# A change to a kernel

A Trainium2 kernel in raw Bass. Each change is traced through the code before it is run; then its result is given, and at the end why.

## The inputs

The reference program's inputs, by name, type and shape:

~~~text
L0_attn_x: float32 [16, 256, 128]
L0_attn_Wq: float32 [128, 128]
L0_attn_bq: float32 [128]
L0_attn_Wk: float32 [128, 128]
L0_attn_bk: float32 [128]
L0_attn_Wv: float32 [128, 128]
L0_attn_bv: float32 [128]
L0_attn_Wo: float32 [128, 128]
L0_attn_bo: float32 [128]
L0_ffn_wqkv: float32 [2, 128, 1536]
L0_ffn_q_scale: float32 [2, 64]
L0_ffn_k_scale: float32 [2, 64]
L0_ffn_wo: float32 [2, 512, 128]
L0_ffn_ln_g: float32 [2, 128]
L0_ffn_ln_b: float32 [2, 128]
L0_ffn_w1: float32 [2, 128, 682]
L0_ffn_b1: float32 [2, 682]
L0_ffn_w2: float32 [2, 341, 128]
L0_ffn_b2: float32 [2, 128]
~~~

## The kernel

This version passes the check below. Parts that the changes do not touch are left out, as marked.

~~~python
from contextlib import ExitStack
import numpy as np
import concourse.bass as bass
from concourse import mybir
F32 = mybir.dt.float32
F32R = mybir.dt.float32r
BF16 = mybir.dt.bfloat16
ALU = mybir.AluOpType
ACT = mybir.ActivationFunctionType
AX = mybir.AxisListType.X
# ... lines 11 to 17 stand in the diff
INNER = LOCAL_HEADS * LOCAL_D
HID = int(C * 4 * 2 / 3)
FULL_HEADS, FULL_D = 16, 8
PAD_D = 32
CHUNKS = INNER // P
HALF = C // 2
HID_ROWS = [min(P, HID - P * n) for n in range((HID + P - 1) // P)]
HC = len(HID_ROWS)
EPS = 1e-5
NORM_FLOOR = 1e-12
MASKED = -1e30
LOCAL_KEY0 = P - WINDOW
LOCAL_COLS = P + T - LOCAL_KEY0
# ... lines 31 to 37 stand in the diff
QKV_LAYER = {"enter": 0, "mid": 1, "from_full": 0}
def heads_of(phase):
# ... lines 40 to 111 stand in the diff
        "S": {"scores_ready": 1, "max_ready": 1, "probs_ready": 1},
        "N": {"vector_step": 1, "probs_scaled": 1},
        "T": {"probs_turned": 1, "turned_copied": 1},
# ... lines 115 to 122 stand in the diff
        "WOF": {"state_ready": 1},
        "XADD": {"x_ready": 1},
        "STATE": {"state_set": 1},
        "SPLIT": {"vector_step": 1, "split_ready": 1},
        "Q": {"squares_ready": 1, "squares_summed": 1, "rope_parts": 1, "vector_step": 1, "pool_step": 2, "rope_ready": 1},
        "VAL": {"values_ready": 1},
        "VALF": {"values_ready": 1},
        "R": {"qk_ready": 1},
        "QF": {"qk_ready": 1},
    }[kind].copy()
# ... lines 133 to 148 stand in the diff
    return {step: n for n, step in enumerate(x for x in ORDER if x[0] in kinds)}
HEAD_NO = numbered({"S"})
DENSE_NO = numbered(DENSE)
ROPE_NO = numbered({"Q"})
HEAD_AT = {n: step for step, n in HEAD_NO.items()}
V_BEFORE = {}
# ... lines 155 to 171 stand in the diff
            return ctx.enter_context(nc.sbuf_tensor(name, shape, dt))
        def psum(name):
# ... lines 174 to 184 stand in the diff
        w1_lo = sb("w1_lo", [P, LAYERS, 2 * HID], F32R)
        wf_hi = sb("wf_hi", [P, 3, FULL_HEADS * PAD_D], F32R)
        wf_lo = sb("wf_lo", [P, 3, FULL_HEADS * PAD_D], F32R)
        wo = sb("wo", [P, LAYERS, CHUNKS, C])
        w2 = sb("w2", [P, LAYERS, HC, C])
        wof = sb("wof", [P, CHUNKS, C])
        lng = sb("lng", [P, LAYERS])
        lnb = sb("lnb", [P, LAYERS])
        b1 = sb("b1", [P, LAYERS, 2 * HC])
        b1f = sb("b1f", [P, LAYERS, 2 * HC])
# ... lines 195 to 243 stand in the diff
        w_loaded = sem("w_loaded")
        f_loaded = sem("f_loaded")
        x_loaded = [sem(f"x_loaded{s}") for s in range(STREAMS)]
        stored = [sem(f"stored{s}") for s in range(STREAMS)]
# ... lines 248 to 252 left out
        sems = {name: sem(name) for name in TOTAL}
        def need(eng, i, name, step, back=0):
            eng.wait_ge(sems[name], i * TOTAL[name] + (NTH[name][step] - back))
        block = ctx.enter_context(nc.Block())
# ... lines 257 to 263 stand in the diff
            at = P * (n % HC) + (HID if n >= HC else 0)
            return at, HID_ROWS[n % HC]
        @block.sync
        def _(sp):
            def load_x(n, s):
                sp.dma_start(x_in[s][:], x_dram[n, s]).then_inc(x_loaded[s], 16)
# ... lines 270 to 272 left out
            def load(dst, src):
                sp.dma_start(dst, src).then_inc(w_loaded, 16)
                return 1
            with nc.allow_non_contiguous_dma(reason="bias columns, once"):
# ... lines 277 to 283 stand in the diff
                for m, w in enumerate(("L0_attn_Wq", "L0_attn_Wk", "L0_attn_Wv")):
                    n += load(stagef[:, m], a[w])
                for l in range(LAYERS):
# ... lines 287 to 297 left out
                sp.wait_ge(pads_cleared, 1)
                m = 0
                for j in range(P // PAD_D):
                    rows = slice(PAD_D * j, PAD_D * j + FULL_D)
                    for b, name in enumerate(("L0_attn_bq", "L0_attn_bk", "L0_attn_bv")):
                        sp.dma_start(biasf[rows, b, :], a[name].rearrange("(c j d) -> j d c", j=4, d=FULL_D)[j]).then_inc(f_loaded, 16)
                        m += 1
                    sp.dma_start(wof[rows], a["L0_attn_Wo"].rearrange("(c j d) n -> j d c n", j=4, d=FULL_D)[j]).then_inc(f_loaded, 16)
                    m += 1
# ... lines 307 to 313 stand in the diff
                    load_x(i + 1, s)
                for s in range(STREAMS):
                    store(i, s)
# ... lines 317 to 323 stand in the diff
            nc.gpsimd.memset(biasf[:], 0.0)
            nc.gpsimd.memset(wof[:], 0.0).then_inc(pads_cleared, 1)
            nc.gpsimd.memset(ident[:], 0.0)
# ... lines 327 to 330 left out
            nc.gpsimd.memset(probs_local[:], 0.0).then_inc(cleared, 1)
            pool.wait_ge(cleared, 1)
            n = 1
            def select(t, base, step, chan, op, fill):
                nonlocal n
                nc.gpsimd.affine_select(out=t, in_=t, compare_op=op, fill=fill, base=base,
                                        pattern=[[step, t.shape[1]]], channel_multiplier=chan).then_inc(cleared, 1)
# ... lines 338 to 347 left out
            assert n == 1 + N_SELECTS
            def norm_scale(i, step):
                s = step[1]
# ... lines 351 to 363 stand in the diff
                                        roped_raw[:, u].rearrange("p (h d) -> p h d", d=LOCAL_D),
# ... lines 365 to 389 stand in the diff
            def copy_turned(i, step):
                g = head_no(step)
                need(act, i, "probs_turned", step)
# ... lines 393 to 396 left out
                nc.scalar.activation(turned[:, g % TURNED, 0:cols], ps_turned[g % 2][:, 0:cols],
                                     ACT.Copy).then_inc(sems["turned_copied"], 1)
            def copy_heads(i, step):
                s, ph, n = step[1:]
                need(act, i, "heads_summed", step)
                if is_full(ph):
                    c = n // 2
                    nc.scalar.activation(o_t[s][:, c], ps_heads[:, 0:T], ACT.Identity,
                                         bias=biasf[:, 2, c:c + 1]).then_inc(sems["heads_copied"], 1)
                else:
                    nc.scalar.activation(o_t[s][:, n], ps_heads[:, 0:T], ACT.Copy).then_inc(sems["heads_copied"], 1)
            def dense(i, step):
# ... lines 409 to 411 left out
                if kind == "STATE":
                    nc.scalar.activation(state[s][0:HALF, 0:T], bank[0:HALF, 0:T], ACT.Copy)
                    nc.scalar.activation(state[s][HALF:C, 1:T + 1], bank[HALF:C, 0:T], ACT.Copy).then_inc(sems["state_set"], 1)
                if kind == "LNT":
# ... lines 416 to 424 stand in the diff
                    dst = (q_t if n % 2 == 0 else k_t)[s]
                    nc.scalar.activation(dst[:, :, P * (n // 2):P * (n // 2 + 1)],
                                         bank[:].rearrange("p (c q) -> p c q", c=CHUNKS), ACT.Copy).then_inc(sems["qk_ready"], 1)
                if kind == "QF":
                    dst, scale = ((q_t, FULL_SCALE), (k_t, 1.0))[n // 2]
                    for m in range(2):
                        c = 2 * (n % 2) + m
                        last = nc.scalar.activation(dst[s][:, c], bank[:, T * m:T * (m + 1)], ACT.Identity,
                                                    bias=biasf[:, n // 2, c:c + 1], scale=scale)
# ... lines 434 to 451 stand in the diff
        def _(dve):
            links = [0]
            def link(ins):
                links[0] += 1
# ... lines 456 to 463 stand in the diff
            for l in range(LAYERS):
                nc.vector.tensor_copy(wqkv_hi[:, l], stage[:, l])
                nc.vector.tensor_scalar(scaled1[:, l], stage1[:, l], lng[:, l:l + 1], None, ALU.mult)
# ... lines 467 to 482 left out
            for l in range(LAYERS):
                for m in range(2 * HC):
                    rows = w1_cols(m)[1]
                    nc.vector.tensor_tensor(b1f[0:rows, l, m:m + 1], b1[0:rows, l, m:m + 1],
                                            ps_heads[0:rows, 2 * HC * l + m:2 * HC * l + m + 1], ALU.add)
            dve.wait_ge(f_loaded, 16 * N_FLOADS)
            nc.vector.tensor_scalar(biasf[:, 0], biasf[:, 0], FULL_SCALE, None, ALU.mult).then_inc(weights_ready, 1)
# ... lines 490 to 503 stand in the diff
                need(dve, i, "vector_step", step)
                nc.vector.tensor_scalar(probs[:, u, 0:P], probs[:, u, 0:P], prob_inv[:, u, 0:1], None, ALU.mult)
                nc.vector.tensor_scalar(probs[:, u, at:P + T], probs[:, u, at:P + T], prob_inv[:, u, 1:2], None,
                                        ALU.mult).then_inc(sems["probs_scaled"], 1)
            def layer_norm(i, step, source):
                s = step[1]
                for t in range(TILES):
                    last = nc.vector.bn_stats(bn[s][:, t], source[t])
                last.then_inc(sems["vector_step"], 1)
                need(dve, i, "vector_step", step, 1)
                nc.vector.memset(var_eps[s][:], 0.0)
                for t in range(TILES):
                    last = nc.vector.bn_aggr(mean_var[s][:, t], bn[s][:, t])
# ... lines 517 to 523 stand in the diff
                last.then_inc(sems["normed"], 1)
            def add_to_state(s, bank, dst, bias):
                for rows, at in ((slice(0, HALF), 0), (slice(HALF, C), 1)):
# ... lines 527 to 530 left out
                    else:
                        last = nc.vector.scalar_tensor_tensor(out=new, in0=bank[rows, 0:T], scalar=bias[rows], in1=old,
                                                              op0=ALU.add, op1=ALU.add)
                last.then_inc(sems["state_ready"], 1)
            def dense(i, step):
                kind, s, ph, n = step
                bank = ps_dense[DENSE_NO[step] % DENSE_BANKS] if kind in DENSE else None
# ... lines 538 to 548 stand in the diff
                    else:
                        need(dve, i, "state_ready", last_step({"W2"}, step))
                    nc.vector.tensor_copy(h_hi[s][:], state[s][:, 0:T]).then_inc(sems["vector_step"], 1)
                    need(dve, i, "vector_step", step)
                    nc.vector.tensor_tensor(h_lo[s][:], state[s][:, 0:T], h_hi[s][:].bitcast(F32),
                                            ALU.subtract).then_inc(sems["split_ready"], 1)
                elif kind == "LNT":
                    need(dve, i, "high_ready", step)
                    nc.vector.tensor_tensor(h_lo[s][:], bank[:, 0:T], h_hi[s][:].bitcast(F32),
                                            ALU.subtract).then_inc(sems["split_ready"], 1)
                elif kind == "Q":
# ... lines 560 to 568 stand in the diff
                                            bank[:].rearrange("p (h d) -> p h d", d=LOCAL_D),
                                            table[:, 0, m:m + 1].to_broadcast([P, LOCAL_HEADS, LOCAL_D]), ALU.mult)
                    need(dve, i, "vector_step", step)
                    nc.vector.tensor_scalar(sums_floor[:, u], sums[:, u], NORM_FLOOR * NORM_FLOOR, None,
                                            ALU.max).then_inc(sems["squares_summed"], 1)
                    hd = LOCAL_D // 2
                    for half in range(2):
                        dst, src = hd * half, hd * (1 - half)
                        last = nc.vector.tensor_tensor(
                            part_sin[:, u].rearrange("p (h d) -> p h d", d=LOCAL_D)[:, :, dst:dst + hd],
                            bank[:].rearrange("p (h d) -> p h d", d=LOCAL_D)[:, :, src:src + hd],
                            table[:, 1, m:m + 1, dst:dst + hd].to_broadcast([P, LOCAL_HEADS, hd]), ALU.mult)
                    last.then_inc(sems["rope_parts"], 1)
# ... lines 582 to 589 stand in the diff
                    if kind == "WO":
                        add_to_state(s, bank, None, None)
                    if kind == "LNH":
                        layer_norm(i, step, [bank[:, P * t:P * (t + 1)] for t in range(TILES)])
                    if kind == "W2":
                        l = DENSE_LAYER[what]
                        add_to_state(s, bank, y_t[s] if l == LAYERS - 1 else None, b2[:, l:l + 1])
# ... lines 597 to 616 stand in the diff
            pe.wait_ge(w_loaded, 16 * N_WLOADS)
            for l in range(LAYERS):
                for m in range(2 * HC):
                    at, rows = w1_cols(m)
                    last = nc.tensor.matmul(ps_heads[0:rows, 2 * HC * l + m:2 * HC * l + m + 1], stage1[:, l, at:at + rows],
                                            lnb[:, l:l + 1], start=True, stop=True)
            last.then_inc(fold_summed, 1)
            pe.wait_ge(weights_ready, 1)
            pe.wait_ge(cleared, 1 + N_SELECTS)
            def split_matmul(dst, hi, lo, w_hi, w_lo, moving_weights):
                for n, (h, w) in enumerate(((hi, w_hi), (lo, w_hi), (hi, w_lo))):
                    lhs, rhs = (h, w) if moving_weights else (w, h)
                    last = nc.tensor.matmul(dst, lhs, rhs, start=(n == 0), stop=(n == 2))
                return last
# ... lines 631 to 641 stand in the diff
                else:
                    cols, mask, per, rows, key0 = LOCAL_COLS, mask_local, 2, LOCAL_D, LOCAL_KEY0
                    at = LOCAL_D * (h % per)
                q, k = q_t[s][at:at + rows, h // per], k_t[s][at:at + rows, h // per]
                for part, tok, keys in ((slice(0, P), slice(0, P), slice(0, P)), (slice(P, cols), slice(P, T), slice(key0, T))):
                    nc.tensor.matmul(bank[:, part], ident_b[:], mask[:, part], start=True, stop=False)
                    last = nc.tensor.matmul(bank[:, part], q[:, tok], k[:, keys], start=False, stop=True)
# ... lines 649 to 655 stand in the diff
                if is_full(step[2]):
                    for n in range(3):
                        last = nc.tensor.transpose(bank[:, P * n:P * (n + 1)], probs_full[:, u, P * n:P * (n + 1)], ident[:])
# ... lines 659 to 662 left out
                last.then_inc(sems["probs_turned"], 1)
            def values(i, step):
# ... lines 665 to 682 left out
                last.then_inc(sems["heads_summed"], 1)
            def dense(i, step):
                kind, s, ph, n = step
                what = PHASES[ph][1]
                no = DENSE_NO[step]
# ... lines 688 to 693 stand in the diff
                    w = wof if kind == "WOF" else wo[:, DENSE_LAYER[what]]
                    for c in range(CHUNKS):
                        last = nc.tensor.matmul(bank[:, 0:T], w[:, c], o_t[s][:, c], start=(c == 0), stop=(c == CHUNKS - 1))
                if kind == "LNH":
                    need(pe, i, "state_ready", last_step({"WO"}, step))
# ... lines 699 to 705 stand in the diff
                    need(pe, i, "state_ready", last_step({"W2", "WOF"}, step))
                    for t in range(TILES):
                        last = nc.tensor.transpose(bank[:, P * t:P * (t + 1)], y_t[s][:, P * t:P * (t + 1)], ident[:])
# ... lines 709 to 711 left out
                if kind == "W1":
                    l = DENSE_LAYER[what]
                    for m, at0 in ((HC + n, 0), (n, T)):
                        at, rows = w1_cols(m)
                        last = split_matmul(bank[0:rows, at0:at0 + T], hi[:], lo[:], w1_hi[:, l, at:at + rows],
                                            w1_lo[:, l, at:at + rows], False)
                if kind == "W2":
# ... lines 719 to 725 stand in the diff
                    tok, cols = slice(P * t, P * (t + 1)), slice(INNER * m, INNER * (m + 1))
                    last = split_matmul(bank[:], hi[:, tok], lo[:, tok], wqkv_hi[:, l, cols], wqkv_lo[:, l, cols], True)
                if kind == "VALF":
                    tok = slice(P * n, P * (n + 1))
                    last = split_matmul(bank[:], hi[:, tok], lo[:, tok], wf_hi[:, 2], wf_lo[:, 2], True)
                if kind == "QF":
                    for m in range(2):
                        c = 2 * (n % 2) + m
                        cols = slice(P * c, P * (c + 1))
                        last = split_matmul(bank[:, T * m:T * (m + 1)], hi[:], lo[:], wf_hi[:, n // 2, cols],
# ... lines 736 to 742 stand in the diff
            with pe.Fori(0, ITERS) as i:
                for step in ORDER:
                    if step[0] == "S":
# ... lines 746 to 783 left out
~~~

## The check

Each version is built for the chip and then run in the instruction-level simulator with its race detector on. The run must end, and the outputs must be finite and agree with the reference within bounds. A version can fail by a data race, a semaphore race, a deadlock, NaN or inf, wrong values, a read of memory that it has not written, or a refusal by the build. The simulator fills memory that was never written with NaN and refuses most reads of bytes that still belong to an earlier tile.

## Change 1, to the kernel above

~~~diff
--- before.py
+++ after.py
@@ -11,7 +11,7 @@
 P = 128
 SEQS, T, C = 16, 256, 128
 TILES = T // P
-STREAMS = 2
+STREAMS = 4
 LAYERS = 2
 LOCAL_HEADS, LOCAL_D = 8, 64
 WINDOW = 64
@@ -31,7 +31,10 @@
 FULL_COLS = P + T
 FULL_SCALE = float(np.float32(1.0) / np.sqrt(np.float32(FULL_D)))
 DENSE_BANKS = 3
-TURNED = 4
+SCORE_BANKS = 2
+PROBS = 4
+TURNED = 6
+ROPES = 2
 PHASES = [("D", "enter"), ("A", 0), ("D", "mid"), ("A", 1), ("D", "to_full"), ("A", "full"),
           ("D", "from_full"), ("A", 0), ("D", "mid"), ("A", 1), ("D", "leave")]
 DENSE_LAYER = {"mid": 0, "to_full": 1, "leave": 1}
@@ -40,72 +43,108 @@
     return FULL_HEADS if PHASES[phase][1] == "full" else LOCAL_HEADS
 def is_full(phase):
     return PHASES[phase][1] == "full"
-def head_steps(s, ph):
-    n = heads_of(ph)
-    rounds = []
-    for k in range(n + 3):
-        r = []
-        if k < n:
-            r.append(("S", s, ph, k))
-        if k >= 3 and k % 2 == 1 and k - 2 < n + 1:
-            r.append(("V", s, ph, (k - 3) // 2))
-        if 1 <= k <= n:
-            r.append(("N", s, ph, k - 1))
-            r.append(("T", s, ph, k - 1))
-        if r:
-            rounds.append(r)
-    return rounds
-def dense_steps(s, ph):
+DEPTH = 2
+def dense_parts(s, ph):
     what = PHASES[ph][1]
-    st = []
+    front, back = [], []
     if what == "enter":
-        st += [("COPY", s, ph, 0)]
+        front += [("COPY", s, ph, 0)]
     if what in DENSE_LAYER:
-        st += [("WO", s, ph, 0), ("LNH", s, ph, 0), ("LNT", s, ph, 0)]
-        st += [("W1", s, ph, n) for n in range(HC)] + [("W2", s, ph, 0)]
+        front += [("WO", s, ph, 0), ("LNH", s, ph, 0), ("NORM", s, ph, 0), ("LNT", s, ph, 0)]
+        front += [("W1", s, ph, n) for n in range(HC)] + [("W2", s, ph, 0)]
     if what == "from_full":
-        st += [("WOF", s, ph, 0)]
+        front += [("WOF", s, ph, 0)]
     if what in ("to_full", "from_full", "leave"):
-        st += [("XADD", s, ph, 0)]
+        front += [("XADD", s, ph, 0)]
     if what in ("enter", "to_full", "from_full"):
-        st += [("LNX", s, ph, 0)]
+        front += [("LNX", s, ph, 0), ("NORM", s, ph, 1)]
     if what in ("enter", "from_full"):
-        st += [("STATE", s, ph, 0)]
+        front += [("STATE", s, ph, 0)]
     if what in QKV_LAYER:
-        st += [("SPLIT", s, ph, 0)]
-        st += [("Q", s, ph, 0), ("Q", s, ph, 1), ("VAL", s, ph, 0), ("Q", s, ph, 2), ("R", s, ph, 0),
-               ("Q", s, ph, 3), ("R", s, ph, 1), ("VAL", s, ph, 1), ("R", s, ph, 2), ("R", s, ph, 3)]
+        front += [("SPLIT", s, ph, 0)]
+        back += [("Q", s, ph, 0), ("Q", s, ph, 1), ("VAL", s, ph, 0), ("Q", s, ph, 2), ("R", s, ph, 0),
+                 ("Q", s, ph, 3), ("R", s, ph, 1), ("VAL", s, ph, 1), ("R", s, ph, 2), ("R", s, ph, 3)]
     if what == "to_full":
-        st += [("LNT", s, ph, 1)] + [("QF", s, ph, n) for n in range(4)]
-        st += [("VALF", s, ph, n) for n in range(TILES)]
-    return st
+        front += [("LNT", s, ph, 1)]
+        back += [("QF", s, ph, n) for n in range(4)] + [("VALF", s, ph, n) for n in range(TILES)]
+    return front, back
+SPAN = {"WO": 1.7, "LNH": 1.2, "NORM": 1.6, "LNT": 1.6, "W1": 0.0, "W2": 5.0, "WOF": 1.7, "XADD": 1.5,
+        "LNX": 0.5, "STATE": 1.5, "SPLIT": 0.8, "Q": 2.4, "VAL": 0.6, "R": 0.5, "QF": 0.7, "VALF": 0.7, "COPY": 0.5}
 def schedule():
-    order = []
-    for slot in range(len(PHASES) + STREAMS - 1):
-        heads, dense = [], []
-        for s in range(STREAMS):
-            ph = slot - s
-            if 0 <= ph < len(PHASES):
-                if PHASES[ph][0] == "A":
-                    heads += head_steps(s, ph)
-                else:
-                    dense += dense_steps(s, ph)
-        done = 0
-        for n, r in enumerate(heads):
-            upto = len(dense) * (n + 1) // len(heads)
-            order.append(r[0])
-            part = dense[done:upto]
-            done = upto
-            order += part[:1]
-            order += r[1:]
-            order += part[1:]
-        order += dense[done:]
-    return order
+    turns = [(s, ph) for ph in range(1, len(PHASES), 2) for s in range(STREAMS)]
+    first = [0]
+    for _, ph in turns:
+        first.append(first[-1] + heads_of(ph))
+    first += [first[-1] + LOCAL_HEADS * n for n in (1, 2, 3)]
+    placed = []
+    for (s, ph), r in zip(turns, first):
+        for h in range(heads_of(ph)):
+            placed += [(r + h, ("S", s, ph, h)), (r + h + 0.01, ("N", s, ph, h)), (r + h + DEPTH + 0.4, ("T", s, ph, h))]
+            if h % 2 == 1:
+                placed.append((r + h + DEPTH + 1.7, ("V", s, ph, h // 2)))
+    def spread(steps, start, end):
+        total = sum(SPAN[x[0]] for x in steps)
+        at = 0.0
+        for x in steps:
+            at += SPAN[x[0]]
+            placed.append((start + (end - start) * at / total, x))
+    for s in range(STREAMS):
+        for ph in range(0, len(PHASES), 2):
+            front, back = dense_parts(s, ph)
+            if ph == 0:
+                end = first[s] - 1
+                mid, start = end - LOCAL_HEADS, end - 2 * LOCAL_HEADS
+            else:
+                start, mid, end = (first[turns.index((s, ph - 1)) + n] + DEPTH + 2 for n in (1, 2, 3))
+            spread(front, start, mid - 0.1)
+            spread(back, mid, end - 0.1)
+    placed.sort(key=lambda x: x[0])
+    return [x[1] for x in placed]
+DENSE = {"WO", "LNH", "LNT", "W1", "W2", "WOF", "XADD", "STATE", "Q", "VAL", "R", "QF", "VALF"}
 ORDER = schedule()
 assert len(set(ORDER)) == len(ORDER)
-DENSE = {"WO", "LNH", "LNT", "W1", "W2", "WOF", "XADD", "STATE", "Q", "VAL", "R", "QF", "VALF"}
+def last_step(kinds, step):
+    here = ORDER.index(step)
+    for x in reversed(ORDER[:here]):
+        if x[0] in kinds and x[1] == step[1]:
+            return x
+    raise ValueError(step)
 def group_done(step):
     return not is_full(step[2]) or step[3] % 2 == 1
+LASTS = {"S": 0.75, "T": 0.33, "V": 0.5, "WO": 1.8, "W1": 0.64, "W2": 1.3, "WOF": 1.7, "LNH": 0.2, "LNT": 0.2, "XADD": 0.2,
+         "STATE": 0.2, "Q": 0.64, "VAL": 0.64, "VALF": 0.64, "QF": 0.64, "R": 0.43}
+AFTER = {"LNH": ({"WO"}, 1.0), "NORM": ({"LNH", "LNX"}, 1.6), "LNT": ({"NORM"}, 1.2), "STATE": ({"NORM"}, 1.2),
+         "W1": ({"LNT"}, 1.2), "W2": ({"W1"}, 4.5), "XADD": ({"W2", "WOF"}, 1.1), "LNX": ({"XADD", "COPY"}, 0.6),
+         "SPLIT": ({"W2", "STATE"}, 1.2), "Q": ({"SPLIT"}, 0.9), "VAL": ({"SPLIT"}, 0.9), "QF": ({"LNT"}, 1.2),
+         "WO": ({"V"}, 0.8), "WOF": ({"V"}, 0.8)}
+ACT_LAG = {"S": 1.0, "T": 0.2, "V": 0.2, "STATE": 0.2, "LNT": 0.1, "Q": 0.2, "VAL": 0.3, "VALF": 0.3, "R": 0.2, "QF": 0.2,
+           "W1": 0.3}
+DVE_LAG = {"S": 0.1, "N": 0.0, "COPY": 0.0, "WO": 0.2, "LNH": 0.2, "LNX": 0.0, "NORM": 0.0, "LNT": 0.6, "W1": 3.0,
+           "W2": 0.2, "WOF": 0.2, "XADD": 0.2, "SPLIT": 0.0, "Q": 1.2}
+POOL_LAG = {"LNH": 0.0, "LNX": 0.0, "Q": 1.0}
+def planned():
+    at, now = {}, 0.0
+    for step in ORDER:
+        kind, s, ph, n = step
+        start = now
+        if kind in ("N", "T", "R"):
+            before, wait = {"N": ("S", 2.2), "T": ("S", 3.2), "R": ("Q", 5.0)}[kind]
+            start = max(now, at[(before, s, ph, n)] + wait)
+        elif kind == "V":
+            start = max(now, at[("T", s, ph, 2 * n + 1)] + 0.7)
+        elif kind in AFTER:
+            before = last_step(AFTER[kind][0], step)
+            start = max(now, at[before] + AFTER[kind][1])
+        at[step] = start + LASTS.get(kind, 0.0)
+        if kind in LASTS:
+            now = at[step]
+    for step in ORDER:
+        if step[0] == "W1":
+            at[step] = at[step[:3] + (HC - 1,)]
+    return at
+AT = planned()
+def in_turn(lag):
+    return sorted((x for x in ORDER if x[0] in lag), key=lambda x: AT[x] + lag[x[0]])
 def emits(step):
     kind = step[0]
     out = {
@@ -115,8 +154,9 @@
         "V": {"heads_summed": 1, "heads_copied": int(kind == "V" and group_done(step))},
         "COPY": {"x_taken": 1},
         "WO": {"state_ready": 1},
-        "LNH": {"vector_step": 2, "var_ready": 1, "rstd_ready": 1, "normed": 1},
-        "LNX": {"vector_step": 2, "var_ready": 1, "rstd_ready": 1, "normed": 1},
+        "LNH": {"vector_step": 2, "var_ready": 1, "rstd_ready": 1},
+        "LNX": {"vector_step": 2, "var_ready": 1, "rstd_ready": 1},
+        "NORM": {"normed": 1},
         "LNT": {"high_ready": 1, "split_ready": 1},
         "W1": {"gelu_ready": 1, "hidden_ready": 1},
         "W2": {"state_ready": 1},
@@ -133,16 +173,27 @@
     if kind in DENSE:
         out["bank_filled"] = 1
     return out
-RELEASES = {"WO": "state_ready", "LNH": "normed", "LNT": "split_ready", "W1": "hidden_ready",
+RELEASES = {"WO": "state_ready", "NORM": "normed", "LNT": "split_ready", "W1": "hidden_ready",
             "W2": "state_ready", "WOF": "state_ready", "XADD": "x_ready", "STATE": "state_set",
             "Q": "rope_parts", "VAL": "values_ready", "VALF": "values_ready", "R": "qk_ready",
             "QF": "qk_ready"}
+ACT_ORDER = [x for x in in_turn(ACT_LAG) if x[0] != "V" or group_done(x)]
+DVE_ORDER = in_turn(DVE_LAG)
+POOL_ORDER = in_turn(POOL_LAG)
+ORDERS = ((ORDER, ("scores_ready", "probs_turned", "heads_summed", "bank_filled")),
+          (ACT_ORDER, ("probs_ready", "turned_copied", "heads_copied", "state_set", "high_ready", "squares_ready",
+                       "values_ready", "qk_ready", "gelu_ready")),
+          (DVE_ORDER, ("max_ready", "vector_step", "probs_scaled", "x_taken", "state_ready", "var_ready", "normed",
+                       "split_ready", "hidden_ready", "x_ready", "squares_summed", "rope_parts")),
+          (POOL_ORDER, ("rstd_ready", "pool_step", "rope_ready")))
 def tally():
     total, nth = {}, {}
-    for step in ORDER:
-        for name, n in emits(step).items():
-            total[name] = total.get(name, 0) + n
-            nth.setdefault(name, {})[step] = total[name]
+    for order, names in ORDERS:
+        for step in order:
+            for name, n in emits(step).items():
+                if name in names and n:
+                    total[name] = total.get(name, 0) + n
+                    nth.setdefault(name, {})[step] = total[name]
     return total, nth
 TOTAL, NTH = tally()
 def numbered(kinds):
@@ -155,17 +206,11 @@
 for _step in ORDER:
     if _step[0] == "V":
         V_BEFORE[_step] = next((x for x in reversed(ORDER[:ORDER.index(_step)]) if x[0] == "V" and group_done(x)), None)
-LAST = [x for x in ORDER if x[0] == "XADD"][-1]
+LAST = [x for x in DVE_ORDER if x[0] == "XADD"][-1]
 DENSE_AT = {n: step for step, n in DENSE_NO.items()}
 ROPE_AT = {n: step for step, n in ROPE_NO.items()}
 def head_no(step):
     return HEAD_NO[("S",) + step[1:]]
-def last_step(kinds, step):
-    here = ORDER.index(step)
-    for x in reversed(ORDER[:here]):
-        if x[0] in kinds and x[1] == step[1]:
-            return x
-    raise ValueError(step)
 def macaron(nc: bass.Bass, a, out):
     with ExitStack() as ctx:
         def sb(name, shape, dt=F32):
@@ -174,11 +219,6 @@
             return ctx.enter_context(nc.psum_tensor(name, [P, 512], F32))
         def sem(name):
             return ctx.enter_context(nc.semaphore(name))
-        stage = sb("stage", [P, LAYERS, 3 * INNER])
-        stage1 = sb("stage1", [P, LAYERS, 2 * HID])
-        scaled1 = sb("scaled1", [P, LAYERS, 2 * HID])
-        stagef = sb("stagef", [P, 3, C])
-        padded = sb("padded", [P, 3, FULL_HEADS, PAD_D])
         wqkv_hi = sb("wqkv_hi", [P, LAYERS, 3 * INNER], F32R)
         wqkv_lo = sb("wqkv_lo", [P, LAYERS, 3 * INNER], F32R)
         w1_hi = sb("w1_hi", [P, LAYERS, 2 * HID], F32R)
@@ -195,49 +235,56 @@
         b2 = sb("b2", [P, LAYERS])
         bof = sb("bof", [P, 1])
         biasf = sb("biasf", [P, 3, CHUNKS])
-        rope_in = sb("rope_in", [P, TILES, 2, 2, LOCAL_D])
-        qk_scale = sb("qk_scale", [P, 2, LAYERS, LOCAL_D])
         rope = sb("rope", [P, LAYERS, TILES, 2, 2, LOCAL_D])
         ident = sb("ident", [P, P])
         ident_b = sb("ident_b", [P, P], BF16)
         mask_local = sb("mask_local", [P, LOCAL_COLS], BF16)
         mask_full = sb("mask_full", [P, FULL_COLS], BF16)
         neg_half = sb("neg_half", [P, LOCAL_HEADS])
+        neg_max = sb("neg_max", [P, PROBS, TILES])
+        prob_sum = sb("prob_sum", [P, PROBS, TILES])
+        prob_inv = sb("prob_inv", [P, PROBS, TILES])
+        probs_local = sb("probs_local", [P, PROBS, P + T])
         def per_stream(name, shape, dt=F32):
             return [sb(f"{name}{s}", shape, dt) for s in range(STREAMS)]
         x_in = per_stream("x_in", [P, TILES, C])
         x_sb = per_stream("x_sb", [P, TILES, C])
-        x_out = per_stream("x_out", [P, TILES, C])
         state = per_stream("state", [P, T + 1])
         y_t = per_stream("y_t", [P, T])
-        h_hi = per_stream("h_hi", [P, T], F32R)
-        h_lo = per_stream("h_lo", [P, T], F32R)
+        with ExitStack() as setup:
+            def staged(name, shape):
+                return setup.enter_context(nc.sbuf_tensor(name, shape, F32))
+            stage = staged("stage", [P, LAYERS, 3 * INNER])
+            stage1 = staged("stage1", [P, LAYERS, 2 * HID])
+            scaled1 = staged("scaled1", [P, LAYERS, 2 * HID])
+            stagef = staged("stagef", [P, 3, C])
+            padded = staged("padded", [P, 3, FULL_HEADS, PAD_D])
+            rope_in = staged("rope_in", [P, TILES, 2, 2, LOCAL_D])
+            qk_scale = staged("qk_scale", [P, 2, LAYERS, LOCAL_D])
         normal = per_stream("normal", [P, TILES, C])
         bn = per_stream("bn", [P, TILES, 6])
         mean_var = per_stream("mean_var", [P, TILES, 2])
         var_eps = per_stream("var_eps", [P, TILES])
         rstd = per_stream("rstd", [P, TILES])
         q_t = per_stream("q_t", [P, CHUNKS, T])
+        o_t = q_t
         k_t = per_stream("k_t", [P, CHUNKS, T])
         val = per_stream("val", [P, TILES, INNER])
-        o_t = per_stream("o_t", [P, CHUNKS, T])
-        gelu = per_stream("gelu", [P, HC, T])
-        hidden = per_stream("hidden", [P, HC, T])
-        squares = sb("squares", [P, 2, INNER])
-        sums = sb("sums", [P, 2, LOCAL_HEADS])
-        sums_floor = sb("sums_floor", [P, 2, LOCAL_HEADS])
-        rnorm = sb("rnorm", [P, 2, LOCAL_HEADS])
-        part_cos = sb("part_cos", [P, 2, INNER])
-        part_sin = sb("part_sin", [P, 2, INNER])
-        roped_raw = sb("roped_raw", [P, 2, INNER])
-        roped = sb("roped", [P, 2, INNER])
-        neg_max = sb("neg_max", [P, 2, TILES])
-        prob_sum = sb("prob_sum", [P, 2, TILES])
-        prob_inv = sb("prob_inv", [P, 2, TILES])
-        probs_local = sb("probs_local", [P, 2, P + T])
-        probs_full = sb("probs_full", [P, 2, P + T])
+        h_hi = [sb(f"h_hi{n}", [P, T], F32R) for n in range(2)] * (STREAMS // 2)
+        h_lo = [sb(f"h_lo{n}", [P, T], F32R) for n in range(2)] * (STREAMS // 2)
+        gelu = sb("gelu", [P, HC, T])
+        hidden = sb("hidden", [P, HC, T])
+        squares = sb("squares", [P, ROPES, INNER])
+        sums = sb("sums", [P, ROPES, LOCAL_HEADS])
+        sums_floor = sb("sums_floor", [P, ROPES, LOCAL_HEADS])
+        rnorm = sb("rnorm", [P, ROPES, LOCAL_HEADS])
+        part_cos = sb("part_cos", [P, ROPES, INNER])
+        part_sin = sb("part_sin", [P, ROPES, INNER])
+        roped_raw = part_cos
+        roped = sb("roped", [P, ROPES, INNER])
+        probs_full = sb("probs_full", [P, PROBS, P + T])
         turned = sb("turned", [P, TURNED, P + T])
-        ps_scores = [psum(f"ps_scores{n}") for n in range(2)]
+        ps_scores = [psum(f"ps_scores{n}") for n in range(SCORE_BANKS)]
         ps_turned = [psum(f"ps_turned{n}") for n in range(2)]
         ps_heads = psum("ps_heads")
         ps_dense = [psum(f"ps_dense{n}") for n in range(DENSE_BANKS)]
@@ -257,7 +304,7 @@
         x_dram = a["L0_attn_x"].rearrange("(n s) (t p) c -> n s p t c", s=STREAMS, p=P)
         out_dram = out.rearrange("(n s) (t p) c -> n s p t c", s=STREAMS, p=P)
         ITERS = SEQS // STREAMS
-        N_WLOADS = 1 + 2 * LAYERS + 3 + LAYERS * (3 + 2 * HC) + 4
+        N_WLOADS = 3 + 2 * LAYERS + 3 + LAYERS * (3 + 2 * HC) + 4
         N_FLOADS = 4 * P // PAD_D
         N_SELECTS = 8
         def w1_cols(n):
@@ -277,7 +324,7 @@
                 n += load(rope_in[:], a["rope"].rearrange("(t p) a b d -> p t a b d", p=P))
                 for m, name in enumerate(("L0_ffn_q_scale", "L0_ffn_k_scale")):
                     src = a[name].rearrange("(o l) d -> o l d", o=1).to_broadcast([P, LAYERS, LOCAL_D])
-                    sp.dma_start(qk_scale[:, m], src).then_inc(stored[m], 16)
+                    n += load(qk_scale[:, m], src)
                 for l in range(LAYERS):
                     n += load(stage[:, l], a["L0_ffn_wqkv"][l])
                     n += load(stage1[:, l], a["L0_ffn_w1"][l])
@@ -307,7 +354,7 @@
                 assert m == N_FLOADS
             def store(i, s):
                 need(sp, i, "x_ready", ("XADD", s, len(PHASES) - 1, 0))
-                sp.dma_start(out_dram[i, s], x_out[s][:]).then_inc(stored[s], 16)
+                sp.dma_start(out_dram[i, s], x_sb[s][:]).then_inc(stored[s], 16)
             with sp.Fori(0, ITERS - 1) as i:
                 for s in range(STREAMS):
                     need(sp, i, "x_taken", ("COPY", s, 0, 0))
@@ -317,7 +364,7 @@
             for s in range(STREAMS):
                 store(ITERS - 1, s)
             for s in range(STREAMS):
-                sp.wait_ge(stored[s], 16 * (ITERS + 1))
+                sp.wait_ge(stored[s], 16 * ITERS)
         @block.gpsimd
         def _(pool):
             nc.gpsimd.memset(padded[:], 0.0)
@@ -351,13 +398,13 @@
                 need(pool, i, "var_ready", step)
                 nc.gpsimd.tensor_tensor(rstd[s][:], var_eps[s][:], neg_half[:, 0:TILES], ALU.pow).then_inc(sems["rstd_ready"], 1)
             def rope_join(i, step):
-                u = ROPE_NO[step] % 2
+                u = ROPE_NO[step] % ROPES
                 need(pool, i, "squares_summed", step)
                 nc.gpsimd.tensor_tensor(rnorm[:, u], sums_floor[:, u], neg_half[:], ALU.pow).then_inc(sems["pool_step"], 1)
                 need(pool, i, "rope_parts", step)
                 nc.gpsimd.tensor_tensor(roped_raw[:, u], part_cos[:, u], part_sin[:, u], ALU.add).then_inc(sems["pool_step"], 1)
-                if ROPE_NO[step] >= 2:
-                    before = ROPE_AT[ROPE_NO[step] - 2]
+                if ROPE_NO[step] >= ROPES:
+                    before = ROPE_AT[ROPE_NO[step] - ROPES]
                     need(pool, i, "bank_filled", ("R",) + before[1:])
                 need(pool, i, "pool_step", step)
                 nc.gpsimd.tensor_tensor(roped[:, u].rearrange("p (h d) -> p h d", d=LOCAL_D),
@@ -365,25 +412,25 @@
                                         rnorm[:, u].rearrange("p (h o) -> p h o", o=1).to_broadcast([P, LOCAL_HEADS, LOCAL_D]),
                                         ALU.mult).then_inc(sems["rope_ready"], 1)
             with pool.Fori(0, ITERS) as i:
-                for step in ORDER:
-                    if step[0] in ("LNH", "LNX"):
-                        norm_scale(i, step)
+                for step in POOL_ORDER:
                     if step[0] == "Q":
                         rope_join(i, step)
+                    else:
+                        norm_scale(i, step)
                 need(pool, i, "x_ready", LAST)
         @block.scalar
         def _(act):
             def exp_scores(i, step):
                 s, ph = step[1:3]
                 g = HEAD_NO[step]
-                u = g % 2
+                u, bank = g % PROBS, ps_scores[g % SCORE_BANKS]
                 need(act, i, "max_ready", step)
-                if g >= 2:
-                    need(act, i, "probs_turned", ("T",) + HEAD_AT[g - 2][1:])
+                if g >= PROBS:
+                    need(act, i, "probs_turned", ("T",) + HEAD_AT[g - PROBS][1:])
                 probs, at = (probs_full, P) if is_full(ph) else (probs_local, P + LOCAL_KEY0)
                 cols = FULL_COLS if is_full(ph) else LOCAL_COLS
-                for t, (dst, src) in enumerate(((probs[:, u, 0:P], ps_scores[u][:, 0:P]),
-                                                (probs[:, u, at:P + T], ps_scores[u][:, P:cols]))):
+                for t, (dst, src) in enumerate(((probs[:, u, 0:P], bank[:, 0:P]),
+                                                (probs[:, u, at:P + T], bank[:, P:cols]))):
                     last = nc.scalar.activation(dst, src, ACT.Exp, bias=neg_max[:, u, t:t + 1],
                                                 accum_out=prob_sum[:, u, t:t + 1])
                 last.then_inc(sems["probs_ready"], 1)
@@ -416,9 +463,9 @@
                     nc.scalar.activation(h_hi[s][:], bank[:, 0:T], ACT.Copy).then_inc(sems["high_ready"], 1)
                 if kind == "Q":
                     u = ROPE_NO[step]
-                    if u >= 2:
-                        need(act, i, "squares_summed", ROPE_AT[u - 2])
-                    nc.scalar.activation(squares[:, u % 2], bank[:], ACT.Square).then_inc(sems["squares_ready"], 1)
+                    if u >= ROPES:
+                        need(act, i, "squares_summed", ROPE_AT[u - ROPES])
+                    nc.scalar.activation(squares[:, u % ROPES], bank[:], ACT.Square).then_inc(sems["squares_ready"], 1)
                 if kind in ("VAL", "VALF"):
                     nc.scalar.activation(val[s][:, n], bank[:], ACT.Copy).then_inc(sems["values_ready"], 1)
                 if kind == "R":
@@ -434,18 +481,18 @@
                     last.then_inc(sems["qk_ready"], 1)
                 if kind == "W1":
                     l, rows = DENSE_LAYER[PHASES[ph][1]], HID_ROWS[n]
-                    nc.scalar.activation(gelu[s][0:rows, n], bank[0:rows, 0:T], ACT.Gelu,
+                    nc.scalar.activation(gelu[0:rows, n], bank[0:rows, 0:T], ACT.Gelu,
                                          bias=b1f[0:rows, l, HC + n:HC + n + 1]).then_inc(sems["gelu_ready"], 1)
             act.wait_ge(weights_ready, 1)
             with act.Fori(0, ITERS) as i:
-                for step in ORDER:
+                for step in ACT_ORDER:
                     if step[0] == "S":
                         exp_scores(i, step)
-                    if step[0] == "T":
+                    elif step[0] == "T":
                         copy_turned(i, step)
-                    if step[0] == "V" and group_done(step):
+                    elif step[0] == "V":
                         copy_heads(i, step)
-                    if step[0] in ("STATE", "LNT", "Q", "VAL", "VALF", "R", "QF", "W1"):
+                    else:
                         dense(i, step)
                 need(act, i, "x_ready", LAST)
         @block.vector
@@ -456,8 +503,6 @@
                 ins.then_inc(setup_step, 1)
                 dve.wait_ge(setup_step, links[0])
             dve.wait_ge(w_loaded, 16 * N_WLOADS)
-            for s in range(STREAMS):
-                dve.wait_ge(stored[s], 16)
             dve.wait_ge(pads_cleared, 1)
             for s in range(STREAMS):
                 nc.vector.memset(state[s][HALF:C, 0:1], 0.0)
@@ -490,14 +535,15 @@
             dve.wait_ge(weights_ready, 1)
             dve.wait_ge(cleared, 1 + N_SELECTS)
             def row_max(i, step):
-                u = HEAD_NO[step] % 2
+                g = HEAD_NO[step]
+                u, bank = g % PROBS, ps_scores[g % SCORE_BANKS]
                 cols = FULL_COLS if is_full(step[2]) else LOCAL_COLS
                 need(dve, i, "scores_ready", step)
-                nc.vector.tensor_reduce(neg_max[:, u, 0:1], ps_scores[u][:, 0:P], AX, ALU.max, negate=True)
-                nc.vector.tensor_reduce(neg_max[:, u, 1:2], ps_scores[u][:, P:cols], AX, ALU.max,
+                nc.vector.tensor_reduce(neg_max[:, u, 0:1], bank[:, 0:P], AX, ALU.max, negate=True)
+                nc.vector.tensor_reduce(neg_max[:, u, 1:2], bank[:, P:cols], AX, ALU.max,
                                         negate=True).then_inc(sems["max_ready"], 1)
             def scale_probs(i, step):
-                u = head_no(step) % 2
+                u = head_no(step) % PROBS
                 probs, at = (probs_full, P) if is_full(step[2]) else (probs_local, P + LOCAL_KEY0)
                 need(dve, i, "probs_ready", ("S",) + step[1:])
                 nc.vector.reciprocal(prob_inv[:, u], prob_sum[:, u]).then_inc(sems["vector_step"], 1)
@@ -517,7 +563,9 @@
                 last.then_inc(sems["vector_step"], 1)
                 need(dve, i, "vector_step", step)
                 nc.vector.tensor_scalar(var_eps[s][:], mean_var[s][:, :, 1], EPS, None, ALU.add).then_inc(sems["var_ready"], 1)
-                need(dve, i, "rstd_ready", step)
+            def normalise(i, step, source):
+                s = step[1]
+                need(dve, i, "rstd_ready", last_step({"LNH", "LNX"}, step))
                 for t in range(TILES):
                     last = nc.vector.tensor_scalar(normal[s][:, t], source[t], mean_var[s][:, t, 0:1], rstd[s][:, t:t + 1],
                                                    ALU.subtract, ALU.mult)
@@ -538,11 +586,19 @@
                 what = PHASES[ph][1]
                 if kind == "COPY":
                     dve.wait_ge(x_loaded[s], i * 16 + 16)
+                    dve.wait_ge(stored[s], i * 16)
                     nc.vector.tensor_copy(x_sb[s][:], x_in[s][:]).then_inc(sems["x_taken"], 1)
                 elif kind == "LNX":
                     before = last_step({"XADD", "COPY"}, step)
                     need(dve, i, "x_taken" if before[0] == "COPY" else "x_ready", before)
                     layer_norm(i, step, [x_sb[s][:, t] for t in range(TILES)])
+                elif kind == "NORM":
+                    before = last_step({"LNH", "LNX"}, step)
+                    if before[0] == "LNH":
+                        bank = ps_dense[DENSE_NO[before] % DENSE_BANKS]
+                        normalise(i, step, [bank[:, P * t:P * (t + 1)] for t in range(TILES)])
+                    else:
+                        normalise(i, step, [x_sb[s][:, t] for t in range(TILES)])
                 elif kind == "SPLIT":
                     if last_step({"STATE", "W2"}, step)[0] == "STATE":
                         need(dve, i, "state_set", last_step({"STATE"}, step))
@@ -560,9 +616,9 @@
                     u, t, m = ROPE_NO[step], n // 2, n % 2
                     table = rope[:, QKV_LAYER[what], t]
                     need(dve, i, "squares_ready", step)
-                    if u >= 2:
-                        need(dve, i, "rope_ready", ROPE_AT[u - 2])
-                    u %= 2
+                    if u >= ROPES:
+                        need(dve, i, "rope_ready", ROPE_AT[u - ROPES])
+                    u %= ROPES
                     nc.vector.tensor_reduce(sums[:, u], squares[:, u].rearrange("p (h d) -> p h d", d=LOCAL_D), AX,
                                             ALU.add).then_inc(sems["vector_step"], 1)
                     nc.vector.tensor_tensor(part_cos[:, u].rearrange("p (h d) -> p h d", d=LOCAL_D),
@@ -582,8 +638,8 @@
                 elif kind == "W1":
                     l, rows = DENSE_LAYER[what], HID_ROWS[n]
                     need(dve, i, "gelu_ready", step)
-                    nc.vector.scalar_tensor_tensor(out=hidden[s][0:rows, n], in0=bank[0:rows, T:2 * T],
-                                                   scalar=b1f[0:rows, l, n:n + 1], in1=gelu[s][0:rows, n],
+                    nc.vector.scalar_tensor_tensor(out=hidden[0:rows, n], in0=bank[0:rows, T:2 * T],
+                                                   scalar=b1f[0:rows, l, n:n + 1], in1=gelu[0:rows, n],
                                                    op0=ALU.add, op1=ALU.mult).then_inc(sems["hidden_ready"], 1)
                 else:
                     need(dve, i, "bank_filled", step)
@@ -597,20 +653,17 @@
                     if kind == "WOF":
                         nc.vector.tensor_scalar(y_t[s][:], bank[:, 0:T], bof[:, 0:1], None, ALU.add).then_inc(sems["state_ready"], 1)
                     if kind == "XADD":
-                        if what == "leave":
-                            dve.wait_ge(stored[s], i * 16 + 16)
-                        dst = x_out if what == "leave" else x_sb
-                        nc.vector.scalar_tensor_tensor(out=dst[s][:].rearrange("p t c -> p (t c)"), in0=bank[:, 0:T],
+                        nc.vector.scalar_tensor_tensor(out=x_sb[s][:].rearrange("p t c -> p (t c)"), in0=bank[:, 0:T],
                                                        scalar=1.0 if what == "from_full" else 0.5,
                                                        in1=x_sb[s][:].rearrange("p t c -> p (t c)"),
                                                        op0=ALU.mult, op1=ALU.add).then_inc(sems["x_ready"], 1)
             with dve.Fori(0, ITERS) as i:
-                for step in ORDER:
+                for step in DVE_ORDER:
                     if step[0] == "S":
                         row_max(i, step)
                     elif step[0] == "N":
                         scale_probs(i, step)
-                    elif step[0] in ("COPY", "LNX", "SPLIT") or (step[0] in DENSE and step[0] not in ("STATE", "VAL", "VALF", "R", "QF")):
+                    else:
                         dense(i, step)
         @block.tensor
         def _(pe):
@@ -631,11 +684,11 @@
             def scores(i, step):
                 _, s, ph, h = step
                 g = HEAD_NO[step]
-                bank = ps_scores[g % 2]
+                bank = ps_scores[g % SCORE_BANKS]
                 if h == 0:
                     need(pe, i, "qk_ready", last_step({"R", "QF"}, step))
-                if g >= 2:
-                    need(pe, i, "probs_ready", HEAD_AT[g - 2])
+                if g >= SCORE_BANKS:
+                    need(pe, i, "probs_ready", HEAD_AT[g - SCORE_BANKS])
                 if is_full(ph):
                     cols, mask, per, rows, key0 = FULL_COLS, mask_full, P // PAD_D, FULL_D, 0
                     at = PAD_D * (h % per)
@@ -649,7 +702,7 @@
                 last.then_inc(sems["scores_ready"], 1)
             def turn(i, step):
                 g = head_no(step)
-                bank, u = ps_turned[g % 2], g % 2
+                bank, u = ps_turned[g % 2], g % PROBS
                 if g >= 2:
                     need(pe, i, "turned_copied", ("T",) + HEAD_AT[g - 2][1:])
                 need(pe, i, "probs_scaled", ("N",) + step[1:])
@@ -688,6 +741,8 @@
                 bank = ps_dense[no % DENSE_BANKS]
                 if no >= DENSE_BANKS:
                     before = DENSE_AT[no - DENSE_BANKS]
+                    if before[0] == "LNH":
+                        before = ("NORM",) + before[1:]
                     need(pe, i, RELEASES[before[0]], before)
                 if kind in ("WO", "WOF"):
                     need(pe, i, "heads_copied", last_step({"V"}, step))
@@ -699,7 +754,7 @@
                     for t in range(TILES):
                         last = nc.tensor.transpose(bank[:, P * t:P * (t + 1)], state[s][:, P * t:P * (t + 1)], ident[:])
                 if kind in ("LNT", "STATE"):
-                    need(pe, i, "normed", last_step({"LNH", "LNX"}, step))
+                    need(pe, i, "normed", last_step({"NORM"}, step))
                     for t in range(TILES):
                         last = nc.tensor.transpose(bank[:, P * t:P * (t + 1)], normal[s][:, t], ident[:])
                 if kind == "XADD":
@@ -719,7 +774,7 @@
                     need(pe, i, "hidden_ready", last_step({"W1"}, step))
                     l = DENSE_LAYER[what]
                     for c, rows in enumerate(HID_ROWS):
-                        last = nc.tensor.matmul(bank[:, 0:T], w2[0:rows, l, c], hidden[s][0:rows, c], start=(c == 0), stop=(c == HC - 1))
+                        last = nc.tensor.matmul(bank[:, 0:T], w2[0:rows, l, c], hidden[0:rows, c], start=(c == 0), stop=(c == HC - 1))
                 if kind in ("Q", "VAL"):
                     l = QKV_LAYER[what]
                     t, m = (n // 2, n % 2) if kind == "Q" else (n, 2)
@@ -736,7 +791,7 @@
                                             wf_lo[:, n // 2, cols], False)
                 if kind == "R":
                     need(pe, i, "rope_ready", ("Q",) + step[1:])
-                    u = ROPE_NO[("Q",) + step[1:]] % 2
+                    u = ROPE_NO[("Q",) + step[1:]] % ROPES
                     for c in range(CHUNKS):
                         last = nc.tensor.transpose(bank[:, P * c:P * (c + 1)], roped[:, u, P * c:P * (c + 1)], ident[:])
                 last.then_inc(sems["bank_filled"], 1)
~~~

### Trace

1. Diff, in order.
- Constants: STREAMS 4, SCORE_BANKS 2, PROBS 4, TURNED 6, ROPES 2.
- `schedule()` places steps by position; `planned()` gives times `AT`; `in_turn(lag)` gives separate ACT, DVE and Pool orders.
- NORM is split from LNH/LNX; `tally` counts each semaphore along its own engine's order.
- Setup staging sits in a nested stack under normal/bn/q_t/k_t. `o_t = q_t`, `roped_raw = part_cos`; h_hi/h_lo shared by s and s+2; gelu/hidden shared by all; x_out gone.
- qk_scale moves to w_loaded (N_WLOADS 1 to 3); stored counts drop by one.
- Slot and bank indices become g % PROBS, g % SCORE_BANKS, u % ROPES.
- Engines iterate their own orders; PE's bank release for LNH becomes NORM's `normed`.

2. Space. INNER=512, HID=341, HC=3. Names before the per-stream lists come to about 69.7 KB; x_in, x_sb, state and y_t for four streams add 16.4 KB. Staging is 33,952 bytes, later overlaid by normal through k_t. Four streams of normal to val add 53.6 KB, the shared rest about 42 KB. The total is near 182 KB, well below about 208 KB. PSUM: 2+2+1+3 = 8 banks.

3. Staging overlay: is an overlaid buffer written before setup ends? Staging spans normal, bn, q_t and most of k_t. Buffers cleared early (probs_local, state, biasf, wof) are allocated before the overlay. DVE and ACT reach their loops only past `wait_ge(weights_ready, 1)`; Pool's rstd write waits for `var_ready`. The unseen setup lines 467 to 482 are not judged. Closed as far as printed.

4. Loads and stores. qk_scale gives two loads, matching 3 in place of 1. COPY waits `stored[s]` at 16i, so iteration 1 waits for the first store before overwriting x_sb. The last wait is 16*ITERS. Consistent.

5. Aliases.
- `o_t = q_t`: local V n overwrites chunk n, used by heads 2n and 2n+1. S 2n+1 precedes V n on PE, and ACT waits for `heads_summed`. In the full phase, the copy at odd n covers chunk n//2, heads 4c to 4c+3, all scored by then.
- gelu/hidden: fronts of consecutive turns have disjoint windows, and PE's W2 waits for `hidden_ready` before a later stream's W1. No overwrite.
- h_hi/h_lo: stream s+2's front begins where stream s's back ends. At the phase 0 join, s=2's back ends at 14.9, and s=0's phase 2 LNT stands at 16.05.

6. Head slots. `neg_max` slot g%4: PE's S g waits for `probs_ready` of g-2, so exp g-4 is over. `prob_sum`: exp g waits for `probs_turned` of g-4, which follows `probs_scaled`. T g-4 stands at position g-1.6, ahead of S g on PE. No cycle here.

7. Independent orders with three dense banks: can DVE stand at a step whose PE work needs a bank that a later DVE step releases? PE has
`before = DENSE_AT[no - DENSE_BANKS]` and `need(pe, i, RELEASES[before[0]], before)`, with W1 mapped to `hidden_ready`, a DVE increment. `planned()` contains no bank release. DVE lags are W1 3.0 and Q 1.2.

8. First W1 by hand: s=0, phase 2. `first` = 0, 8, 16, 24, 32... The front window has start = first[1]+4 = 12 and mid = 20. Spans: WO 1.7, LNH 1.2, NORM 1.6, LNT 1.6, W1 0, W2 5.0, SPLIT 0.8; total 11.9 over 7.9. LNT and all three W1 stand at 12 + 6.1*7.9/11.9 = 16.05; W2 at 19.37.

9. What is next on PE? Phase 0, s=3: end = 24-1 = 23, mid = 15. Its back has total span 12.8 over 7.9, so Q0 stands at 15 + 2.4*7.9/12.8 = 16.48 and Q1 at 17.96. Stream 2's phase 0 back ended at 14.9; stream 1's phase 2 front starts at 20. Between 16.05 and 16.48 stands only the T at 16.4 (r+h = 14). The next V is at 16.7. PE order is therefore W1_0, W1_1, W1_2, T, Q0(s=3).

10. Banks: W1_0, W1_1 and W1_2 take dense numbers m, m+1, m+2, and Q0 takes m+3. `DENSE_AT[m]` is W1_0, so PE's Q0 waits for `hidden_ready` of W1_0.

11. DVE order. `planned()` sets every W1 to the time of W1_2; call it w. T: `max(now, at[S]+3.2)`; since the S at 14.0 the PE clock has gained at least 0.33+0.5+0.75+0.33+0.75+0.2+1.92 = 4.78, so T ends at w+0.33. Q0 starts at `max(now, SPLIT+0.9)`.

12. Could SPLIT push Q0 later? SPLIT of s=3 stands at 14.9; its STATE is at 7 + 4.1*7.9/4.9 = 13.61. STATE+1.2 is covered by PE work before 14.9 or nearly so, and from SPLIT to w lie S 15, T 15.4, S 16, LNT and three W1, over 3.9. So `now` rules: Q0 is at w + 0.33 + 0.64 = w+0.97. DVE keys: Q0 w+2.17, W1 w+3.0. `DVE_ORDER` puts Q0(s=3) before W1_0, W1_1, W1_2.

13. Follow the machine. DVE at Q0 issues `need(dve, i, "squares_ready", step)`. ACT raises that after squaring Q0's bank, so PE must have produced Q0. (ACT's wait at 409 to 411 is unseen; without one ACT would square a bank not yet filled, a race instead.) PE stands at Q0 waiting for `hidden_ready` of W1_0, whose sole increment is in DVE's W1 branch, behind Q0 in the same in-order stream. `hidden_ready` is still below its target since these are the first W1 steps of iteration 0. PE waits on DVE, DVE on ACT, ACT on PE: a closed cycle, independent of timing.

14. Does the pattern recur? In steady state W1 is at 4.05 of the window and Q2 at 4.81 with T 4.4 and V 4.7 between: Q2 at w+1.47, key w+2.67, still below w+3.0. The inversion is general.

15. Pool order: LNH 0.0 and Q 1.0 against DVE 0.2 and 1.2 are the same difference, so those two agree; LNX differs by 0.2, but NORM, the DVE step that waits on Pool's LNX, stands at least 1.6 later. No second cycle found.

16. Weighing. Space, aliases and store counts close on printed lines. The DVE/PE cycle over the dense banks is met in the first iteration on every schedule, before any output is stored. The forecast is a hang.

Verdict before the run: it deadlocks (chance of passing: 6 in 100).

### Result

The version deadlocked.

~~~text
DeadlockException: Deadlock detected!
simulate(): machine quiescent with 9 timeline(s) still parked — deadlock:
  Core 0: PE waits for DVE, DVE waits for PE.
  The program has branches, so an instruction said to be still to come may never run.
  Core 0: PE is stuck at I-9346 (EventSemaphore, just before kernel.py:755): rope_parts (Sem134) is 11 and must be >= 12. DVE I-4669 (TensorTensor, kernel.py:633) adds 1 on each pass of its loop, and DVE is stuck in that loop at I-5036; 63 more instructions would add to it.
  Core 0: DVE is stuck at I-5036 (BNStats, kernel.py:557): bank_filled (Sem115) is 32 and must be >= 33. PE I-8918 (Matmult, kernel.py:759) adds 1 on each pass of its loop, and PE is stuck in that loop at I-9346; 323 more instructions would add to it.
  Core 0: PL is stuck at I-407 (TensorTensor, kernel.py:399): var_ready (Sem130) is 4 and must be >= 5. DVE I-4621 (TensorScalarPtr, kernel.py:565) adds 1 on each pass of its loop, and DVE is stuck in that loop at I-5036; 27 more instructions would add to it.
  Core 0: SP is stuck at I-14323 (FusedRegOps, just before kernel.py:357): x_ready (Sem139) is 0 and must be >= 9. DVE I-5984 (TensorScalarPtr, kernel.py:656) would add 1, but comes 562 instructions after I-5036, where DVE is stuck; 11 more instructions w
~~~

## Trying a fix

PE at line 755 is stream 0's phase 2 LNH, waiting for `rope_parts` 12, the release of stream 2's Q 3; DVE waits for `bank_filled` 33, that same LNH. Between them PE runs STATE (stream 3) and R 1, so with three banks LNH reuses the bank of Q 3. `planned()` puts LNH about 0.83 after Q 3, so its DVE key, +0.2, comes to 1.03 and sorts before Q's 1.2. Pool and SP wait behind DVE; the message is cut. The W1 inversion in steps 10 to 12 has the same root: `planned()` holds no bank release. This repair is to start each dense step no earlier than its bank's release key, with W1 tied to the last W1. In this repair NORM must follow LNH by 1.6 without `now`, or its release could sort too late. Mending `planned()` serves all kinds; a single lag would not.

~~~diff
--- before.py
+++ after.py
@@ -124,5 +124,5 @@
 POOL_LAG = {"LNH": 0.0, "LNX": 0.0, "Q": 1.0}
 def planned():
-    at, now = {}, 0.0
+    at, now, filled = {}, 0.0, []
     for step in ORDER:
         kind, s, ph, n = step
@@ -135,11 +135,21 @@
         elif kind in AFTER:
             before = last_step(AFTER[kind][0], step)
-            start = max(now, at[before] + AFTER[kind][1])
+            after = at[before] + AFTER[kind][1]
+            start = after if kind == "NORM" else max(now, after)
+        if kind in DENSE:
+            if len(filled) >= DENSE_BANKS:
+                before = filled[-DENSE_BANKS]
+                if before[0] == "LNH":
+                    lag = AFTER["NORM"][1]
+                else:
+                    lag = DVE_LAG.get(before[0], ACT_LAG.get(before[0], 0.0))
+                start = max(start, at[before] + lag)
+            filled.append(step)
         at[step] = start + LASTS.get(kind, 0.0)
         if kind in LASTS:
             now = at[step]
-    for step in ORDER:
-        if step[0] == "W1":
-            at[step] = at[step[:3] + (HC - 1,)]
+        if kind == "W1" and n == HC - 1:
+            for m in range(HC):
+                at[step[:3] + (m,)] = at[step]
     return at
 AT = planned()
~~~

Every dense step now starts no earlier than its bank's release key, so nothing PE makes at or after it sorts ahead of that release on DVE or ACT. This covers Q before LNH and W1 before Q. Space and semaphore totals stay. The risks are the Pool wait on R, which follows PE over a longer stretch where streams 3 and 0 overlap, and a hidden race in the overlays or in left-out lines. Recounting the printed waits shows no second cycle. Chance of passing: 76 in 100.

The patched version passed the check.

The run confirms the patched plan in the simulator (the patched version was not run on a chip); the NORM, W1 and bank hunks were tested only together. The patch cures the fault: DVE, ACT and Pool keep their own orders, and only planned starts change. `scores` also waits for `probs_ready` of g-2, which the plan does not charge; by keys, 1.0 against at least 1.5, nothing inverts there.

## Why change 1 failed

The rule comes from the code: `need(pe, i, RELEASES[before[0]], before)` is a real wait, so an engine order made from planned times must agree with it. A plan that contains the wait, with the reuse no earlier than the release's key, ensures this; a plan that leaves it out agrees only where the keys allow it. In the kernel before the change PE, ACT, DVE and Pool all walked one `ORDER`, in which a release always came before the step that reuses its bank. A chip would hang too: the hang page of the Trainium skill names unsatisfiable semaphore waits as a cause of hangs.

The trace in hindsight. Right mechanism, wrong pair: step 7 decided it, noting that "`planned()` contains no bank release", but the steps built on it took W1 against Q0 of stream 3.

Step 13's "PE stands at Q0 waiting for `hidden_ready` of W1_0" is false: PE stopped earlier, at LNH of stream 0. Step 16 names no pair, and it holds: a DVE/PE cycle over the dense banks was met in the first iteration.

The W1 inversion (keys w+2.17 and w+3.0) recounts correctly, but the run stopped before reaching it. In the patched version Q0 starts at w+3.0 or later, giving a DVE key of w+4.84 or later, behind W1. Step 14's "The inversion is general" is too wide: in the leave phase of stream 0, W1 stands at 3.82 of the window, S 4.0, T 4.4 and V 4.7 come before Q2 of stream 3, and Q2's DVE key is w+3.42 or later, behind W1.

Step 13 sets aside the unseen ACT wait. Step 3 leaves unseen setup lines unjudged.

To carry over. When each engine gets its own step order from a time plan, check every wait the code issues, bank releases included, against the orders that come out: walk PE's dense steps with the bank count, and see that the release of the reused bank, on DVE or ACT, sorts before every step of that engine that needs what PE makes at or after the reuse.
